# A change to a kernel

A Trainium2 kernel in raw Bass. Each change is traced through the code before it is run; then its result is given, and at the end why.

## The kernel

This version passes the check below. Parts that the changes do not touch are left out, as marked.

~~~python
from contextlib import ExitStack
import numpy as np
import concourse.bass as bass
from concourse import mybir
F32 = mybir.dt.float32
F16 = mybir.dt.float16
BF16 = mybir.dt.bfloat16
I32 = mybir.dt.int32
U32 = mybir.dt.uint32
ALU = mybir.AluOpType
ACT = mybir.ActivationFunctionType
AX = mybir.AxisListType
P = 128
EPS = 1e-5
def at_least(eng, sem, count):
    if isinstance(count, int) and count <= 0:
        return
    eng.wait_ge(sem, count)
def lm_tower(nc, x, table, proj, Wq, bq, Wk, bk, Wv, bv, Wg, bg, We, be, W1, b1, W2, b2, Wp, bp, gamma, beta, out):
    B, S = x.shape
    VOCAB, RANK = table.shape
    D = proj.shape[0]
    G, E = We.shape[0], We.shape[2]
    H = W1.shape[3]
    NT = B * S // P
    TOKENS = NT * P
# ... lines 27 to 32 stand in the diff
    C = 1 + G
    SLOTS = 4
    ROUNDS = -(-(K * TOKENS // P + EX - 1) // SLOTS)
# ... lines 36 to 38 left out
    EARLY = (B - 2) * CB
    FULL = K * TOKENS // P // SLOTS
    assert (CB, RANK, K) == (2, 64, 2) and HC * P == H and S == CB * P
# ... lines 42 to 44 left out
    with ExitStack() as ctx:
        def sb(name, shape, dt=F32):
            return ctx.enter_context(nc.sbuf_tensor(name, shape, dt))
        def sem(name):
            return ctx.enter_context(nc.semaphore(name))
        diff = sb("diff", [P, P])
        ident = sb("ident", [P, P])
        before = sb("before", [P, P], BF16)
# ... lines 53 to 59 left out
        carry = sb("carry", [P, EX, NT])
        row_id = sb("row_id", [P, K, NT])
        dump = sb("dump", [P, ROUNDS, SLOTS])
# ... lines 63 to 73 stand in the diff
        Wp_m = sb("Wp_m", [P, D])
        Wp_r = sb("Wp_r", [DR + EX + 1, D])
        b2_s = sb("b2_s", [EX, D])
        b2T_m = sb("b2T_m", [P, EX])
        b2T_r = sb("b2T_r", [DR, EX])
        b2p = sb("b2p", [EX, D])
# ... lines 80 to 97 stand in the diff
        stats = sb("stats", [P, 2, CB, 6])
        mv = sb("mv", [P, 3, CB, 2])
        ve = sb("ve", [P, 3, CB])
        sd = sb("sd", [P, 3, CB])
        rs = sb("rs", [P, 3, CB])
        tn = sb("tn", [P, 3, CB])
        lg = sb("lg", [P, NT * C, 4])
        runs_known, steps_known, pos_step = (sem(n) for n in ("runs_known", "steps_known", "pos_step"))
        hot_own = sem("hot_own")
        lg_read, experts_counted, experts_mm, tokens_known = (sem(n) for n in (
# ... lines 108 to 121 left out
        both = sb("both", [P, NT, EX], BF16)
# ... lines 123 to 159 left out
        xs_r = [sb(f"xs_r{u}", [DR + 1, P]) for u in range(2)]
        W1_m = [sb(f"W1_m{u}", [P, H]) for u in range(SLOTS)]
        W1_r = [sb(f"W1_r{u}", [DR + 1, H]) for u in range(SLOTS)]
# ... lines 163 to 165 left out
        ys = sb("ys", [P, K, NT, D])
        room = ys[:, 0, :, :].rearrange("p i d -> p (i d)").bitcast(F16)
        hot_lane = room[:, 0:K * NT * P].rearrange("p (m l) -> p m l", l=P)
        hot_tile = room[:, K * NT * P:K * NT * (P + ST)].rearrange("p (m t) -> p m t", t=ST)
        mixT_m = sb("mixT_m", [P, 2, P])
# ... lines 171 to 193 stand in the diff
        ps_tot = pX[1][:, 0:NT * EX].rearrange("p (i e) -> p i e", e=EX)
        ps_inv = pY[0][:, 0:ST]
        ps_expert_row = pY[1][0:1, 0:P]
        ps_experts = pY[1][0:1, 0:STP]
# ... lines 198 to 217 stand in the diff
        lg_ready, lg_exp = sem("lg_ready"), sem("lg_exp")
        picked, counted = sem("picked"), sem("counted")
        hot, hot_t, inv_mm, routed, pool_done, slots_known, ends_known, experts_known, proj_twice = (sem(n) for n in (
            "hot", "hot_t", "inv_mm", "routed", "pool_done", "slots_known", "ends_known", "experts_known", "proj_twice"))
        resid = sem("resid")
        token_copied, dest_copied, pool_passed = sem("token_copied"), sem("dest_copied"), sem("pool_passed")
        tok_in = [sem(f"tok_in{u}") for u in range(SLOTS)]
        w_in = [sem(f"w_in{u}") for u in range(SLOTS)]
        sent = [sem(f"sent{u}") for u in range(SLOTS)]
        xs_mm, xs_ev, up_mm, gelu_done, down_mm, y_ev = (sem(n) for n in (
            "xs_mm", "xs_ev", "up_mm", "gelu_done", "down_mm", "y_ev"))
        moe_done = sem("moe_done")
        ys_in = [sem(f"ys_in{b}") for b in range(B)]
        y1w, mix_done, mixT_mm, mixT_ev, proj_mm, fin_done, fin_out = (sem(n) for n in (
            "y1w", "mix_done", "mixT_mm", "mixT_ev", "proj_mm", "fin_done", "fin_out"))
        var3, sd3, root_step, norm3, z_done, gam_done = (sem(n) for n in (
            "var3", "sd3", "root_step", "norm3", "z_done", "gam_done"))
        W1_e = W1.rearrange("g e d h -> (g e) d h")
        b1_e = b1.rearrange("g e h -> (g e) h")
        W2_e = W2.rearrange("g e (p j) d -> (g e) p (j d)", j=HC)
# ... lines 238 to 246 stand in the diff
        block = ctx.enter_context(nc.Block())
        @block.sync
        def _(sp):
            with nc.allow_non_contiguous_dma(reason="small weights and ids"):
                sp.dma_start(ids[:, :].rearrange("p (b c) -> p b c", c=CB),
# ... lines 252 to 259 stand in the diff
                sp.dma_start(gate_m[:, 1:C, :], we[0:P]).then_inc(gate_in, 16)
                sp.dma_start(gate_r[:, 1:C, :], we[P:D]).then_inc(gate_in, 16)
                sp.dma_start(gate_b[:, 0, :], bg.partition_broadcast(P)).then_inc(gate_in, 16)
                sp.dma_start(gate_b[:, 1:C, :], be.partition_broadcast(P)).then_inc(gate_in, 16)
                sp.dma_start(b2_s[:, :], b2.rearrange("g e d -> (g e) d")).then_inc(b2_in, 16)
                sp.dma_start(Wp_m[:, :], Wp[0:P, :]).then_inc(b2_in, 16)
                sp.dma_start(Wp_r[0:DR, :], Wp[P:D, :]).then_inc(b2_in, 16)
                sp.dma_start(Wp_r[DR + EX:DR + EX + 1, :], bp.rearrange("(a d) -> a d", a=1)).then_inc(tail_in, 16)
                sp.dma_start(gam[:, :], gamma.partition_broadcast(P)).then_inc(tail_in, 16)
                sp.dma_start(bet[:, :], beta.partition_broadcast(P)).then_inc(tail_in, 16)
# ... lines 270 to 276 stand in the diff
                e = sp.value_load(expert[0:1, bass.ds(t, 1)], min_val=0, max_val=EX - 1)
                sp.dma_start(W1_m[u][:, :], W1_e[bass.ds(e, 1), 0:P, :].rearrange("a d h -> (a d) h")).then_inc(w_in[u], 16)
                sp.dma_start(W1_r[u][0:DR, :], W1_e[bass.ds(e, 1), P:D, :].rearrange("a d h -> (a d) h")).then_inc(w_in[u], 16)
                sp.dma_start(W1_r[u][DR:DR + 1, :], b1_e[bass.ds(e, 1), :]).then_inc(w_in[u], 16)
# ... lines 281 to 310 left out
            for b in range(B):
                sp.wait_ge(fin_done, b + 1)
                sp.dma_start(out_b[b], fin[:, CB * b:CB * b + CB, :]).then_inc(fin_out, 16)
            sp.wait_ge(fin_out, 16 * B)
        @block.gpsimd
        def _(pool):
# ... lines 317 to 320 left out
            for i in range(NT):
                pool.indirect_dma_start(emb[:, i, :], None, table, bass.IndirectOffsetOnAxis(
                    ap=ids[:, i:i + 1].bitcast(U32), axis=0)).then_inc(gathered[i // CB], 16)
# ... lines 324 to 330 left out
            pool.wait_ge(tail_in, 48)
            pool.wait_ge(x2_done, B)
            pool.tensor_tensor(h2[:, :, :], h2[:, :, :], bet[:, :].unsqueeze(1).to_broadcast([P, NT, D]),
                               ALU.add).then_inc(resid, 1)
# ... lines 335 to 354 left out
            pool.tensor_scalar(expert_f[:, :], expert_f[:, :], float(EX - 1), None, ALU.min).then_inc(experts_counted, 1)
            pool.wait_ge(steps_known, 1)
            rows = row_id[:, :, :].rearrange("p k i -> p (k i)")
            for m in range(OWN, K * NT):
                pool.tensor_scalar(hot_tile[:, m, :], lane[:, 0:ST], step_of[:, m:m + 1], rows[:, m:m + 1],
                                   ALU.is_equal, ALU.mult).then_inc(hot_t, 1)
            pool.wait_ge(tokens_known, 1)
            pool.wait_ge(x2_out, 16 * B)
# ... lines 363 to 396 left out
            for b in range(B):
                tiles = slice(CB * b, CB * b + CB)
                pool.wait_ge(gam_done, b + 1)
                pool.tensor_tensor(fin[:, tiles, :], fin[:, tiles, :], h2[:, tiles, :], ALU.add).then_inc(fin_done, 1)
        @block.scalar
        def _(act):
            def copy(dst, src, s=None):
                ins = nc.scalar.activation(dst, src, ACT.Copy)
                if s is not None:
                    ins.then_inc(s, 1)
            loads = [0]
            def load_table(function):
                loads[0] += 1
                nc.scalar.activation(idle[:, loads[0]:loads[0] + 1], idle[:, 0:1], function)
# ... lines 411 to 491 stand in the diff
            def body(t, u):
                v = u % 2
                act.wait_ge(up_mm, t + 1)
                at_least(act, down_mm, t - 1)
                nc.scalar.activation(hT[v][:, :], pA[v][:, 0:H], ACT.Gelu).then_inc(gelu_done, 1)
# ... lines 497 to 507 left out
            def scaled(i):
                act.wait_ge(ys_in[i // CB], 16)
                nc.scalar.activation(ys[:, 0, i, :], ys[:, 0, i, :], ACT.Copy, scale=wk[:, 0, i:i + 1]).then_inc(y1w, 1)
# ... lines 511 to 523 left out
            for b in range(B):
                act.wait_ge(var3, b + 1)
                nc.scalar.activation(sd[:, 2, :], ve[:, 2, :], ACT.Sqrt).then_inc(sd3, 1)
# ... lines 527 to 532 left out
                for c in range(CB):
                    nc.scalar.activation(fin[:, CB * b + c, :], ps_y[b % 3][c], ACT.Identity, bias=nm[:, c:c + 1],
                                         scale=rs[:, 2, c:c + 1]).then_inc(z_done, 1)
# ... lines 536 to 538 left out
        def _(dve):
            made = [0]
            def link(ins):
                made[0] += 1
                ins.then_inc(dve_done, 1)
                dve.wait_ge(dve_done, made[0])
            nc.vector.memset(ones[:, :], 1.0)
            nc.vector.memset(carry[:, :, :], 1.0)
            nc.vector.memset(unit[:, :], 1.0)
# ... lines 548 to 554 stand in the diff
            dve.wait_ge(proj_in, 16)
            nc.vector.tensor_copy(proj_s[:, :, 1, :], proj_s[:, :, 0, :]).then_inc(proj_twice, 1)
            nc.vector.tensor_scalar(before[:, :], diff[:, :], 0.0, -1.0, ALU.is_gt, ALU.add).then_inc(masks, 1)
            dve.wait_ge(consts, 2)
            nc.vector.tensor_scalar(step_i[:, 1:2], step_i[:, 0:1], 2, None, ALU.arith_shift_right)
            link(nc.vector.tensor_scalar(step_i[:, 2:3], step_i[:, 0:1], SLOTS - 1, None, ALU.bitwise_and))
            link(nc.vector.tensor_copy(step_f[:, :], step_i[:, 1:3]))
# ... lines 562 to 567 stand in the diff
                link(nc.vector.tensor_tensor(tn[:, n, :], rs[:, n, :], ve[:, n, :], ALU.mult))
                return nc.vector.tensor_tensor(tn[:, n, :], tn[:, n, :], sd[:, n, :], ALU.add)
            def rsqrt(n, ready, root, count):
                root_input(n, ready)
                dve.wait_ge(root, count)
                link(nc.vector.reciprocal(rs[:, n, :], sd[:, n, :]))
                link(newton(n))
                link(nc.vector.reciprocal(rs[:, n, :], tn[:, n, :]))
            V = nc.vector
            def probabilities(lo, hi, n):
                rows = slice(C * lo, C * hi)
                N = C * (hi - lo)
                lg_v = lg[:, rows, :].rearrange("p (i c) e -> p i (c e)", c=C)
                dve.wait_ge(logits, hi // CB)
                V.tensor_tensor(lg_v, ps_lg[:, 4 * C * lo:4 * C * hi].rearrange("p (i n) -> p i n", n=4 * C),
                                gate_b[:, :, :].rearrange("p c e -> p (c e)").unsqueeze(1).to_broadcast([P, hi - lo, 4 * C]),
                                ALU.add).then_inc(lg_read, 1)
                dve.wait_ge(lg_read, n)
                link(V.tensor_reduce(r4[:, rows], lg[:, rows, :], AX.X, ALU.max))
                V.tensor_tensor(lx[:, rows, :], lg[:, rows, :], r4[:, rows].unsqueeze(2).to_broadcast([P, N, 4]),
                                ALU.subtract).then_inc(lg_ready, 1)
# ... lines 589 to 593 left out
            def top(chosen, best, prob, n, keys, kbest):
# ... lines 595 to 598 left out
                return V.tensor_tensor(chosen, keys, kbest.unsqueeze(2).to_broadcast([P, n, 4]), ALU.is_equal)
            def pick(lo, hi):
                rows, tiles, n = slice(C * lo, C * hi), slice(lo, hi), hi - lo
                link(top(first_v[:, rows, :], pmax_v[:, rows], pr_v[:, rows, :], C * n, key[:, rows, :], kmax[:, rows]))
                link(V.scalar_tensor_tensor(out=pg2[:, tiles, :], in0=first[:, tiles, 0, :], scalar=-4.0,
                                            in1=pr[:, tiles, 0, :], op0=ALU.mult, op1=ALU.add))
                link(top(second[:, tiles, :], gmax2[:, tiles], pg2[:, tiles, :], n, key[:, 0:n, :], kmax[:, 0:n]))
                for k, group in enumerate((first[:, tiles, 0, :], second[:, tiles, :])):
                    ins = V.tensor_tensor(sel[:, k, tiles, :].rearrange("p i (g e) -> p i g e", g=G),
                                          group.unsqueeze(3).to_broadcast([P, n, G, E]), first[:, tiles, 1:C, :], ALU.mult)
                link(ins)
# ... lines 610 to 648 stand in the diff
            pick(EARLY, NT).then_inc(picked, 1)
            dve.wait_ge(counted, 1)
            link(V.tensor_copy(total[:, :, :], ps_tot.rearrange("p i e -> p e i")))
            link(V.tensor_tensor_scan(upto[:, :, :].rearrange("p e i -> p (e i)"),
                                      carry[:, :, :].rearrange("p e i -> p (e i)"),
                                      total[:, :, :].rearrange("p e i -> p (e i)"), 0.0, ALU.mult, ALU.add))
            link(V.tensor_scalar(count_i[:, 0, :], upto[:, :, NT - 1], float(P - 1), None, ALU.add))
            link(V.tensor_scalar(count_i[:, 1, :], count_i[:, 0, :], 7, None, ALU.arith_shift_right))
            link(V.tensor_copy(tiles_e[:, :], count_i[:, 1, :]))
            link(V.tensor_tensor_scan(end_e[:, :], unit[:, :], tiles_e[:, :], 0.0, ALU.mult, ALU.add))
            link(V.tensor_tensor(base_e[:, :], end_e[:, :], tiles_e[:, :], ALU.subtract))
            V.tensor_scalar(base_e[:, :], base_e[:, :], float(P), None, ALU.mult).then_inc(ends_known, 1)
# ... lines 661 to 676 left out
            rows = row_id[:, :, :].rearrange("p k i -> p (k i)")
# ... lines 678 to 681 left out
            V.tensor_tensor(beyond[:, :, :], slot_p[:, 0, :].unsqueeze(1).to_broadcast(pairs),
                            run_end[:, :].unsqueeze(2).to_broadcast(pairs), ALU.is_ge).then_inc(pos_step, 1)
            hot_lanes(range(0, 1))
            dve.wait_ge(pos_step, 1)
            V.tensor_tensor(beyond[:, :, :], beyond[:, :, :], run_step[:, :].unsqueeze(2).to_broadcast(pairs),
                            ALU.mult).then_inc(pos_step, 1)
            hot_lanes(range(1, 2))
            dve.wait_ge(pos_step, 2)
            V.tensor_reduce(moved[:, :], beyond[:, :, :].rearrange("p k m -> p m k"), AX.X, ALU.add).then_inc(pos_step, 1)
            hot_lanes(range(2, 3))
            dve.wait_ge(pos_step, 3)
            V.scalar_tensor_tensor(out=step_of[:, :], in0=slot_p[:, 0, :], scalar=float(SLOTS), in1=moved[:, :],
                                   op0=ALU.mult, op1=ALU.add).then_inc(steps_known, 1)
# ... lines 695 to 697 left out
            for q in range(0, OWN, HALF):
                ms = slice(q, q + HALF)
                V.tensor_tensor(hot_tile[:, ms, :], lane[:, 0:ST].unsqueeze(1).to_broadcast([P, HALF, ST]),
                                step_of[:, ms].unsqueeze(2).to_broadcast([P, HALF, ST]), ALU.is_equal).then_inc(hot_own, 1)
                hot_lanes(range(4 + q, 5 + q))
                dve.wait_ge(hot_own, 2 * q // HALF + 1)
                V.tensor_tensor(hot_tile[:, ms, :], hot_tile[:, ms, :],
                                rows[:, ms].unsqueeze(2).to_broadcast([P, HALF, ST]), ALU.mult).then_inc(hot_own, 1)
# ... lines 706 to 727 left out
            def turned(t, v):
                dve.wait_ge(xs_mm, t + 1)
                at_least(dve, up_mm, t - 1)
                V.tensor_copy(xs_m[v][:, :], pX[v][:, 0:P])
                V.tensor_copy(xs_r[v][:, :], pX[v][0:DR + 1, P:2 * P]).then_inc(xs_ev, 1)
            turned(0, 0)
            turned(1, 1)
            def body(t, u, i):
# ... lines 736 to 739 left out
                V.tensor_copy(yo[u][:, :], pY[v][:, 0:D]).then_inc(y_ev, 1)
# ... lines 741 to 751 left out
            def times_gamma(b):
                dve.wait_ge(z_done, CB * b + CB)
                tiles = slice(CB * b, CB * b + CB)
                V.tensor_tensor(fin[:, tiles, :], fin[:, tiles, :], gam[:, :].unsqueeze(1).to_broadcast([P, CB, D]),
                                ALU.mult).then_inc(gam_done, 1)
            def mix(i):
                dve.wait_ge(y1w, i + 1)
                V.scalar_tensor_tensor(out=mixw[:, i, 0:D], in0=ys[:, 1, i, :], scalar=wk[:, 1, i:i + 1],
                                       in1=ys[:, 0, i, :], op0=ALU.mult, op1=ALU.add).then_inc(mix_done, 1)
            for i in range(2 * CB):
                mix(i)
            for b in range(B):
                for c in range(CB):
                    dve.wait_ge(proj_mm, CB * b + c + 1)
                    ins = V.bn_stats(stats[:, 0, c, :], ps_y[b % 3][c])
                link(ins)
                for c in range(CB):
                    ins = V.bn_aggr(mv[:, 2, c, :], stats[:, 0, c, :])
# ... lines 770 to 774 left out
                V.reciprocal(rs[:, 2, :], sd[:, 2, :]).then_inc(root_step, 1)
# ... lines 776 to 782 left out
                V.reciprocal(rs[:, 2, :], tn[:, 2, :]).then_inc(root_step, 1)
                dve.wait_ge(root_step, 3 * b + 3)
                V.scalar_tensor_tensor(out=nm[:, :], in0=mv[:, 2, :, 0], scalar=-1.0, in1=rs[:, 2, :],
                                       op0=ALU.mult, op1=ALU.mult).then_inc(norm3, 1)
            times_gamma(B - 1)
        @block.tensor
        def _(pe):
            def two(out_ap, m_l, m_r, r_l, r_r):
                pe.matmul(out_ap, m_l, r_l, start=True, stop=False)
                return pe.matmul(out_ap, m_r, r_r, start=False, stop=True)
            pe.wait_ge(masks, 2)
            half = ident[0:D // 2, 0:D // 2]
            pe.wait_ge(proj_twice, 1)
# ... lines 796 to 836 stand in the diff
                    mm.then_inc(x2T_mm, 1)
# ... lines 838 to 899 stand in the diff
                pe.wait_ge(hot, m + 1)
                if m < OWN:
                    pe.wait_ge(hot_own, 2 * (m // (OWN // 2)) + 2)
                at_least(pe, hot_t, m + 1 - OWN)
                mm = pe.matmul(ps_inv, hot_lane[:, m, :], hot_tile[:, m, :], start=(m == 0), stop=(m == K * NT - 1))
            mm.then_inc(inv_mm, 1)
            def turn(t, u, loads):
                v = u % 2
                pe.wait_ge(tok_in[u], loads)
                at_least(pe, xs_ev, t - 1)
                pe.transpose(pX[v][:, 0:P], xg[u][:, 0:P], ident[:, :])
                pe.transpose(pX[v][0:DR + 1, P:2 * P], xg[u][:, P:D1], ident[:, :]).then_inc(xs_mm, 1)
            def up(t, u, loads):
# ... lines 913 to 916 left out
                for j in range(HC):
                    mm = two(pA[v][:, j * P:(j + 1) * P], W1_m[u][:, j::HC], W1_r[u][:, j::HC], xs_m[v][:, :], xs_r[v][:, :])
                mm.then_inc(up_mm, 1)
            def down(t, u):
# ... lines 921 to 923 left out
                for j in range(HC):
                    mm = pe.matmul(pY[v][:, 0:D], hT[v][:, j * P:(j + 1) * P], W2_s[u][:, j, :],
                                   start=(j == 0), stop=(j == HC - 1))
                mm.then_inc(down_mm, 1)
# ... lines 928 to 982 left out
~~~

## The check

Each version is built for the chip and then run in the instruction-level simulator with its race detector on. The run must end, and the outputs must be finite and agree with the reference within bounds. A version can fail by a data race, a semaphore race, a deadlock, NaN or inf, wrong values, a read of memory that it has not written, or a refusal by the build. The simulator fills memory that was never written with NaN and refuses most reads of bytes that still belong to an earlier tile.

## Change 1, to the kernel above

~~~diff
--- before.py
+++ after.py
@@ -27,6 +27,7 @@
     CB = S // P
     DR = D - P
     D1 = D + 1
+    R1 = RANK + 1
     EX = G * E
     K = 2
     HC = H // P
@@ -63,11 +64,15 @@
         ids = sb("ids", [P, NT], I32)
         proj_s = sb("proj_s", [D // 2, 2, 2, RANK])
         projT = sb("projT", [P, D])
-        qkv = sb("qkv", [D // 2, 3, 2, D1])
-        AT_m = sb("AT_m", [P, D1])
-        AT_r = sb("AT_r", [DR + 1, D1])
-        WvT_m = sb("WvT_m", [P, D])
-        WvT_r = sb("WvT_r", [DR + 1, D])
+        PcT = sb("PcT", [P, D])
+        Pc = sb("Pc", [D // 2, 2, RANK])
+        pmean = sb("pmean", [P, 8])
+        mean_w = sb("mean_w", [D // 2, D // 2])
+        vkq = sb("vkq", [D // 2, 3, 2, D1])
+        vkqT = sb("vkqT", [D // 2, 3, 2, D])
+        kq = sb("kq", [D // 2, 2, 2, R1])
+        M1T = sb("M1T", [R1, R1])
+        M2 = sb("M2", [R1, D])
         gate_m = sb("gate_m", [P, C, 4])
         gate_r = sb("gate_r", [DR, C, 4])
         gate_b = sb("gate_b", [P, C, 4])
@@ -80,18 +85,13 @@
         gam = sb("gam", [P, D])
         bet = sb("bet", [P, D])
         emb = sb("emb", [P, NT, RANK])
-        lowT = sb("lowT", [P, 2, P])
-        h = sb("h", [P, NT, D])
+        lowT = sb("lowT", [P, B, P])
         h2 = sb("h2", [P, NT, D])
-        xh = sb("xh", [P, 2, CB, D1])
-        xT_m = sb("xT_m", [P, 2, CB * P])
-        xT_r = sb("xT_r", [DR + 1, 2, CB * P])
-        gram_m = sb("gram_m", [P, 2, D1])
-        gram_r = sb("gram_r", [DR + 1, 2, D1])
-        gv_m = sb("gv_m", [P, 2, D])
-        gv_r = sb("gv_r", [DR + 1, 2, D])
-        bb_m = sb("bb_m", [P, 2, D])
-        bb_r = sb("bb_r", [DR + 1, 2, D])
+        lh = sb("lh", [P, 2, CB, R1])
+        lT = sb("lT", [R1, 2, CB * P])
+        gram = sb("gram", [R1, 2, R1])
+        gv = sb("gv", [R1, 2, D])
+        bb = sb("bb", [R1, 2, D])
         x2 = sb("x2", [P, NT, ROW])
         x2T_m = sb("x2T_m", [P, 2, CB * P])
         x2T_r = sb("x2T_r", [DR, 2, CB * P])
@@ -171,23 +171,25 @@
         mixT_r = sb("mixT_r", [DR + EX + 1, 2, P])
         nm = sb("nm", [P, CB])
         idle = sb("idle", [P, 8])
-        fin = h
+        fin = ys[:, 0, :, :]
         pA = [ctx.enter_context(nc.psum_tensor(f"pA{u}", [P, 1024], F32)) for u in range(2)]
         pX = [ctx.enter_context(nc.psum_tensor(f"pX{u}", [P, 512], F32)) for u in range(2)]
         pY = [ctx.enter_context(nc.psum_tensor(f"pY{u}", [P, 512], F32)) for u in range(2)]
         ps_low = pA[0][:, 0:P]
         ps_lg = pA[0][:, P:P + NT * C * 4]
-        ps_h = [pA[0][:, 512:512 + D], pA[1][:, 0:D]]
-        ps_xm = pA[1][:, 512:512 + CB * P]
-        ps_xr = pA[1][0:DR + 1, 512 + CB * P:1024]
-        ps_x2m, ps_x2r = ps_xm, ps_xr[0:DR, :]
-        ps_gm, ps_gr = pX[0][:, 0:D1], pX[0][0:DR + 1, D1:2 * D1]
-        ps_vm, ps_vr = pX[1][:, 0:D], pX[1][0:DR + 1, D:2 * D]
-        ps_bm, ps_br = pY[0][:, 0:D], pY[0][0:DR + 1, D:2 * D]
+        ps_hc = [pA[0][:, 512:512 + D], pX[1][:, 0:D]]
+        ps_lT = pA[1][0:R1, 0:CB * P]
+        ps_x2m, ps_x2r = pA[1][:, 512:512 + CB * P], pA[1][0:DR, 512 + CB * P:1024]
+        ps_g = pX[0][0:R1, 0:R1]
+        ps_v = pX[0][0:R1, P:P + D]
+        ps_b = pY[0][0:R1, 0:D]
         ps_o = pY[1][:, 0:CB * D].rearrange("p (c d) -> p c d", c=CB)
-        ps_am, ps_ar = pX[0][:, 0:D1], pX[0][0:DR + 1, D1:2 * D1]
-        ps_wm, ps_wr = pX[1][:, 0:D], pX[1][0:DR + 1, D:2 * D]
-        ps_pr = pY[0][:, 0:D]
+        ps_pr = pA[1][:, 0:D]
+        ps_mean = pA[1][0:D // 2, 512:512 + RANK]
+        ps_w = [ps[0:D // 2, 0:2 * D].rearrange("p (b n) -> p b n", b=2) for ps in (pX[0], pY[0], pY[1])]
+        ps_m2 = pY[1][0:RANK, 0:D]
+        ps_kq = pY[0][0:D // 2, 0:4 * RANK].rearrange("p (m a r) -> p m a r", m=2, a=2)
+        ps_m1 = pY[1][0:R1, 0:R1]
         ps_2m, ps_2r = pY[0][:, D:D + EX], pY[0][0:DR, D + EX:D + 2 * EX]
         ps_2p = pY[1][0:EX, 0:D]
         ps_rank = pX[0][:, 0:NT * EX].rearrange("p (i e) -> p i e", e=EX)
@@ -198,20 +200,24 @@
         ps_y = [[pY[c][:, 0:D] for c in range(CB)]] + [[pA[u][:, 512 * c:512 * c + D] for c in range(CB)] for u in range(2)]
         ids_in = sem("ids_in")
         gathered = [sem(f"gathered{b}") for b in range(B)]
-        proj_in, qkv_in, gate_in, tail_in, b2_in, b2p_in = (sem(n) for n in (
-            "proj_in", "qkv_in", "gate_in", "tail_in", "b2_in", "b2p_in"))
+        proj_in, vkq_in, gate_in, tail_in, b2_in, b2p_in = (sem(n) for n in (
+            "proj_in", "vkq_in", "gate_in", "tail_in", "b2_in", "b2p_in"))
         consts, idle_set = sem("consts"), sem("idle_set")
         dve_done = sem("dve_done")
         masks = sem("masks")
-        setup_mm, setup_ev = sem("setup_mm"), sem("setup_ev")
+        projT_mm, projT_ev, mean_mm, PcT_done, Pc_done = (sem(n) for n in (
+            "projT_mm", "projT_ev", "mean_mm", "PcT_done", "Pc_done"))
+        vkqT_mm, vkqT_ev, M2_mm, M2_ev, kq_mm, kq_ev, M1_mm, M1_ev, kq_bias = (sem(n) for n in (
+            "vkqT_mm", "vkqT_ev", "M2_mm", "M2_ev", "kq_mm", "kq_ev", "M1_mm", "M1_ev", "kq_bias"))
+        b2T_mm, b2T_ev, b2p_mm, b2p_ev = (sem(n) for n in ("b2T_mm", "b2T_ev", "b2p_mm", "b2p_ev"))
         low_mm, low_ev = sem("low_mm"), sem("low_ev")
-        h_mm, h_ev, h_norm = sem("h_mm"), sem("h_ev"), sem("h_norm")
-        var1, sd1, var2, sd2 = (sem(n) for n in ("var1", "sd1", "var2", "sd2"))
-        xT_mm, xT_ev = sem("xT_mm"), sem("xT_ev")
+        h_mm, h_read, l_done = sem("h_mm"), sem("h_read"), sem("l_done")
+        var12, sd12 = sem("var12"), sem("sd12")
+        lT_mm, lT_ev = sem("lT_mm"), sem("lT_ev")
         gram_mm, gram_ev = sem("gram_mm"), sem("gram_ev")
         gv_mm, gv_ev = sem("gv_mm"), sem("gv_ev")
         bb_mm, bb_ev = sem("bb_mm"), sem("bb_ev")
-        att_mm, h2_done, x2_done = sem("att_mm"), sem("h2_done"), sem("x2_done")
+        att_mm, h2_ev, x2_done = sem("att_mm"), sem("h2_ev"), sem("x2_done")
         x2_out = sem("x2_out")
         x2T_mm, x2T_ev = sem("x2T_mm"), sem("x2T_ev")
         logits = sem("logits")
@@ -238,9 +244,11 @@
         x_store = x_rows.rearrange("(p i) d -> p i d", i=NT)
         y_load = y_rows[0:K * TOKENS, :].rearrange("(k p i) d -> k p i d", k=K, i=NT)
         out_b = out.rearrange("b (p c) d -> b p c d", c=CB)
-        STEPS = B + 2
+        STEPS = B + 3
         def stage(s, off):
             return 0 <= s - off < B
+        def norms(s):
+            return slice(0 if stage(s, 0) else 1, 2 if stage(s, 2) else 1)
         def tiles_in_use(eng):
             eng.wait_ge(experts_known, 1)
             return eng.value_load(tiles_used[0:1, 0:1], min_val=FULL * SLOTS, max_val=ST)
@@ -252,8 +260,10 @@
                              x.rearrange("b (p c) -> p b c", c=CB)).then_inc(ids_in, 16)
                 sp.dma_start(proj_s[:, :, 0, :], proj.rearrange("(p a) r -> p a r", a=2)).then_inc(proj_in, 16)
                 for n, (w, b) in enumerate(((Wv, bv), (Wk, bk), (Wq, bq))):
-                    sp.dma_start(qkv[:, n, :, 0:D], w.rearrange("(p a) d -> p a d", a=2)).then_inc(qkv_in, 16)
-                    sp.dma_start(qkv[:, n, :, D:D1], b.rearrange("(p a o) -> p a o", a=2, o=1)).then_inc(qkv_in, 16)
+                    sp.dma_start(vkq[:, n, :, 0:D], w.rearrange("(p a) d -> p a d", a=2)).then_inc(vkq_in, 16)
+                for n, b in enumerate((bk, bq)):
+                    sp.dma_start(vkq[:, 1 + n, :, D:D1], b.rearrange("(p a o) -> p a o", a=2, o=1)).then_inc(vkq_in, 16)
+                sp.dma_start(M2[RANK:R1, :], bv.rearrange("(a d) -> a d", a=1)).then_inc(vkq_in, 16)
                 we = We.rearrange("g d e -> d g e")
                 sp.dma_start(gate_m[:, 0, :], Wg[0:P, :]).then_inc(gate_in, 16)
                 sp.dma_start(gate_r[:, 0, :], Wg[P:D, :]).then_inc(gate_in, 16)
@@ -270,7 +280,7 @@
             for b in range(B):
                 sp.wait_ge(x2_done, b + 1)
                 sp.dma_start(x_store[:, CB * b:CB * b + CB, :], x2[:, CB * b:CB * b + CB, :]).then_inc(x2_out, 16)
-            sp.wait_ge(setup_ev, 4)
+            sp.wait_ge(b2p_ev, 1)
             sp.dma_start(Wp_r[DR:DR + EX, :], b2p[:, :]).then_inc(b2p_in, 16)
             sp.wait_ge(experts_known, 1)
             def load(t, u):
@@ -411,81 +421,73 @@
             def exponentials(lo, hi):
                 act.wait_ge(lg_ready, 1 if lo == 0 else 2)
                 nc.scalar.activation(lg[:, C * lo:C * hi, :], lx[:, C * lo:C * hi, :], ACT.Exp).then_inc(lg_exp, 1)
-            def halves(rows):
-                return rows.rearrange("q (p a) -> q a p", a=2)
-            def turned(rows):
-                return rows.rearrange("q (a p) -> q a p", a=2)
-            act.wait_ge(setup_mm, 1)
-            copy(halves(projT[:, :]), turned(ps_pr), setup_ev)
+            act.wait_ge(projT_mm, 1)
+            copy(projT[:, :].rearrange("q (p a) -> q a p", a=2), ps_pr.rearrange("q (a p) -> q a p", a=2), projT_ev)
             act.wait_ge(idle_set, 1)
             load_table(ACT.Sqrt)
-            def attention_weights():
-                act.wait_ge(setup_mm, 2)
-                copy(halves(WvT_m[:, :]), turned(ps_wm))
-                copy(halves(WvT_r[:, :]), turned(ps_wr))
-                nc.scalar.activation(AT_m[:, :], ps_am, ACT.Copy, scale=float(D) ** -0.5)
-                nc.scalar.activation(AT_r[:, :], ps_ar, ACT.Copy, scale=float(D) ** -0.5).then_inc(setup_ev, 1)
+            def low_turned(b):
+                act.wait_ge(low_mm, b + 1)
+                copy(lowT[:, b, :], ps_low, low_ev)
+            low_turned(0)
             for s in range(STEPS):
-                if stage(s, 0):
-                    b = s
-                    act.wait_ge(low_mm, b + 1)
-                    at_least(act, h_mm, b - 1)
-                    copy(lowT[:, b % 2, :], ps_low, low_ev)
+                if s == 0:
+                    for m in range(3):
+                        act.wait_ge(vkqT_mm, m + 1)
+                        copy(vkqT[:, m, :, :], ps_w[m], vkqT_ev)
+                if stage(s, 2):
+                    b = s - 2
+                    act.wait_ge(att_mm, b + 1)
+                    copy(h2[:, CB * b:CB * b + CB, :], ps_o, h2_ev)
+                if stage(s, 3):
+                    b = s - 3
+                    act.wait_ge(x2T_mm, b + 1)
+                    at_least(act, logits, b - 1)
+                    copy(x2T_m[:, b % 2, :], ps_x2m)
+                    copy(x2T_r[:, b % 2, :], ps_x2r, x2T_ev)
+                if stage(s, 1):
+                    b = s - 1
+                    act.wait_ge(gram_mm, b + 1)
+                    at_least(act, gv_mm, b - 1)
+                    copy(gram[:, b % 2, :], ps_g, gram_ev)
+                    act.wait_ge(lT_mm, b + 1)
+                    at_least(act, att_mm, b - 1)
+                    copy(lT[:, b % 2, :], ps_lT, lT_ev)
+                if s == 1:
+                    act.wait_ge(M2_mm, 1)
+                    copy(M2[0:RANK, :].rearrange("q (p a) -> q a p", a=2), ps_m2.rearrange("q (a p) -> q a p", a=2), M2_ev)
+                    act.wait_ge(kq_mm, 1)
+                    copy(kq[:, :, :, 0:RANK], ps_kq, kq_ev)
+                if s == B + 1:
+                    exponentials(0, EARLY)
+                    load_table(ACT.Sqrt)
+                if stage(s, 0) or stage(s, 2):
+                    act.wait_ge(var12, s + 1)
+                    ns = norms(s)
+                    nc.scalar.activation(sd[:, ns, :], ve[:, ns, :], ACT.Sqrt).then_inc(sd12, 1)
+                if s == B or s == B + 1:
+                    load_table(ACT.Exp)
                 if stage(s, 1):
                     b = s - 1
                     act.wait_ge(gv_mm, b + 1)
                     at_least(act, bb_mm, b - 1)
-                    copy(gv_m[:, b % 2, :], ps_vm)
-                    copy(gv_r[:, b % 2, :], ps_vr, gv_ev)
-                if s >= B:
-                    load_table(ACT.Exp)
-                if stage(s, 0):
-                    b = s
-                    act.wait_ge(h_mm, b + 1)
-                    for c in range(CB):
-                        copy(h[:, CB * b + c, :], ps_h[c], h_ev)
-                if stage(s, 2):
-                    b = s - 2
-                    act.wait_ge(x2T_mm, b + 1)
-                    at_least(act, logits, b - 1)
-                    copy(x2T_m[:, b % 2, :], ps_x2m)
-                    copy(x2T_r[:, b % 2, :], ps_x2r, x2T_ev)
-                if s == B:
-                    exponentials(0, EARLY)
-                if stage(s, 0):
-                    act.wait_ge(var1, s + 1)
-                    nc.scalar.activation(sd[:, 0, :], ve[:, 0, :], ACT.Sqrt).then_inc(sd1, 1)
-                if s == 0:
-                    attention_weights()
+                    copy(gv[:, b % 2, :], ps_v, gv_ev)
+                if stage(s, -1):
+                    low_turned(s + 1)
+                if s == 1:
+                    act.wait_ge(M1_mm, 1)
+                    nc.scalar.activation(M1T[:, :], ps_m1, ACT.Copy, scale=float(D) ** -0.5).then_inc(M1_ev, 1)
                 if stage(s, 1):
                     b = s - 1
                     act.wait_ge(bb_mm, b + 1)
                     at_least(act, att_mm, b - 1)
-                    copy(bb_m[:, b % 2, :], ps_bm)
-                    copy(bb_r[:, b % 2, :], ps_br, bb_ev)
-                if stage(s, 0):
-                    b = s
-                    act.wait_ge(gram_mm, b + 1)
-                    at_least(act, gv_mm, b - 1)
-                    copy(gram_m[:, b % 2, :], ps_gm)
-                    copy(gram_r[:, b % 2, :], ps_gr, gram_ev)
-                    act.wait_ge(xT_mm, b + 1)
-                    at_least(act, att_mm, b - 1)
-                    copy(xT_m[:, b % 2, :], ps_xm)
-                    copy(xT_r[:, b % 2, :], ps_xr, xT_ev)
-                if s == B:
-                    load_table(ACT.Sqrt)
-                if stage(s, 1):
-                    b = s - 1
-                    act.wait_ge(var2, b + 1)
-                    nc.scalar.activation(sd[:, 1, :], ve[:, 1, :], ACT.Sqrt).then_inc(sd2, 1)
-            act.wait_ge(setup_mm, 3)
+                    copy(bb[:, b % 2, :], ps_b, bb_ev)
+            act.wait_ge(b2T_mm, 1)
             copy(b2T_m[:, :], ps_2m)
-            copy(b2T_r[:, :], ps_2r, setup_ev)
+            copy(b2T_r[:, :], ps_2r, b2T_ev)
             exponentials(EARLY, NT)
             load_table(ACT.Gelu)
-            act.wait_ge(setup_mm, 4)
-            copy(b2p[:, :], ps_2p, setup_ev)
+            act.wait_ge(b2p_mm, 1)
+            copy(b2p[:, :], ps_2p, b2p_ev)
             act.wait_ge(experts_mm, 1)
             copy(expert[:, :], ps_experts)
             copy(tiles_used[:, :], end_e[0:1, EX - 1:EX], experts_known)
@@ -548,7 +550,8 @@
             nc.vector.memset(idle[:, :], 1.0).then_inc(idle_set, 1)
             nc.vector.memset(x2[:, :, D:ROW], 1.0)
             nc.vector.memset(mixw[:, :, D + EX:D + EX + 1], 1.0)
-            link(nc.vector.memset(xh[:, :, :, D:D1], 1.0))
+            nc.vector.memset(mean_w[:, :], 1.0 / D)
+            link(nc.vector.memset(lh[:, :, :, RANK:R1], 1.0))
             nc.vector.memset(carry[:, :, 0:1], 0.0)
             dve.wait_ge(consts, 1)
             nc.vector.tensor_scalar(ident[:, :], diff[:, :], 0.0, None, ALU.is_equal).then_inc(masks, 1)
@@ -562,6 +565,15 @@
             for k in range(1, SLOTS):
                 ins = nc.vector.tensor_scalar(later[:, k - 1:k], step_f[:, 1:2], float(k), None, ALU.is_ge)
             ins.then_inc(masks, 1)
+            dve.wait_ge(projT_ev, 1)
+            link(nc.vector.bn_stats(pmean[:, 0:6], projT[:, :]))
+            link(nc.vector.bn_aggr(pmean[:, 6:8], pmean[:, 0:6]))
+            nc.vector.tensor_scalar(PcT[:, :], projT[:, :], pmean[:, 6:7], None, ALU.subtract).then_inc(PcT_done, 1)
+            dve.wait_ge(mean_mm, 1)
+            nc.vector.tensor_tensor(Pc[:, :, :], proj_s[:, :, 0, :], ps_mean.unsqueeze(1).to_broadcast([D // 2, 2, RANK]),
+                                    ALU.subtract).then_inc(Pc_done, 1)
+            dve.wait_ge(vkq_in, 96)
+            nc.vector.tensor_copy(kq[:, :, :, RANK:R1], vkq[:, 1:3, :, D:D1]).then_inc(kq_bias, 1)
             def root_input(n, ready):
                 nc.vector.tensor_scalar(ve[:, n, :], mv[:, n, :, 1], EPS, 0.25, ALU.add, ALU.mult).then_inc(ready, 1)
             def newton(n):
@@ -610,39 +622,39 @@
                 return V.tensor_tensor(both[:, tiles, :], sel[:, 0, tiles, :], sel[:, 1, tiles, :], ALU.add)
             for s in range(STEPS):
                 if stage(s, 0):
-                    b = s
+                    dve.wait_ge(h_mm, s + 1)
                     for c in range(CB):
-                        dve.wait_ge(h_ev, CB * b + c + 1)
-                        ins = nc.vector.bn_stats(stats[:, 0, c, :], h[:, CB * b + c, :])
-                    link(ins)
-                    nc.vector.bn_aggr(mv[:, 0, 0, :], stats[:, 0, 0, :])
-                    link(nc.vector.bn_aggr(mv[:, 0, 1, :], stats[:, 0, 1, :]))
-                    rsqrt(0, var1, sd1, b + 1)
-                    at_least(dve, xT_mm, b - 1)
-                    for c in range(CB):
-                        ins = nc.vector.tensor_scalar(xh[:, b % 2, c, 0:D], h[:, CB * b + c, :], mv[:, 0, c, 0:1],
-                                                      rs[:, 0, c:c + 1], ALU.subtract, ALU.mult)
-                    ins.then_inc(h_norm, 1)
-                if s == B:
+                        ins = V.bn_stats(stats[:, 0, c, :], ps_hc[c])
+                    ins.then_inc(h_read, 1)
+                    dve.wait_ge(h_read, s + 1)
+                if s == B + 1:
                     dve.wait_ge(gate_in, 96)
                     dve.wait_ge(consts, 9)
                     probabilities(0, EARLY, 1)
-                if stage(s, 1):
-                    b = s - 1
-                    tiles = slice(CB * b, CB * b + CB)
-                    dve.wait_ge(att_mm, b + 1)
-                    nc.vector.tensor_tensor(h2[:, tiles, :], ps_o, h[:, tiles, :], ALU.add).then_inc(h2_done, 1)
-                    dve.wait_ge(h2_done, b + 1)
+                if stage(s, 2):
+                    b = s - 2
+                    dve.wait_ge(h2_ev, b + 1)
                     for c in range(CB):
-                        ins = nc.vector.bn_stats(stats[:, 1, c, :], h2[:, CB * b + c, :])
+                        ins = V.bn_stats(stats[:, 1, c, :], h2[:, CB * b + c, :])
                     link(ins)
+                if stage(s, 0) or stage(s, 2):
+                    ns = norms(s)
+                    for n in range(ns.start, ns.stop):
+                        for c in range(CB):
+                            ins = V.bn_aggr(mv[:, n, c, :], stats[:, n, c, :])
+                    link(ins)
+                    rsqrt(ns, var12, sd12, s + 1)
+                if stage(s, 0):
+                    b = s
+                    at_least(dve, lT_mm, b - 1)
                     for c in range(CB):
-                        ins = nc.vector.bn_aggr(mv[:, 1, c, :], stats[:, 1, c, :])
-                    link(ins)
-                    rsqrt(1, var2, sd2, b + 1)
+                        ins = V.tensor_scalar(lh[:, b % 2, c, 0:RANK], emb[:, CB * b + c, :], rs[:, 0, c:c + 1], None, ALU.mult)
+                    ins.then_inc(l_done, 1)
+                if stage(s, 2):
+                    b = s - 2
                     for c in range(CB):
-                        ins = nc.vector.tensor_scalar(x2[:, CB * b + c, 0:D], h2[:, CB * b + c, :], mv[:, 1, c, 0:1],
-                                                      rs[:, 1, c:c + 1], ALU.subtract, ALU.mult)
+                        ins = V.tensor_scalar(x2[:, CB * b + c, 0:D], h2[:, CB * b + c, :], mv[:, 1, c, 0:1],
+                                              rs[:, 1, c:c + 1], ALU.subtract, ALU.mult)
                     ins.then_inc(x2_done, 1)
             pick(0, EARLY)
             probabilities(EARLY, NT, 2)
@@ -796,41 +808,70 @@
             for a in range(2):
                 mm = pe.transpose(ps_pr[:, a * D // 2:(a + 1) * D // 2],
                                   proj_s[:, a, :, :].rearrange("p c r -> p (c r)"), half)
-            mm.then_inc(setup_mm, 1)
-            pe.wait_ge(setup_ev, 1)
-            def attention_weights():
-                pe.wait_ge(qkv_in, 16 * 6)
-                for a in range(2):
-                    pe.transpose(ps_wm[:, a * D // 2:(a + 1) * D // 2], qkv[:, 0, a, 0:P], half)
-                    pe.transpose(ps_wr[:, a * D // 2:(a + 1) * D // 2], qkv[:, 0, a, P:D1], half)
-                two(ps_am, qkv[:, 1, 0, 0:P], qkv[:, 1, 1, 0:P], qkv[:, 2, 0, :], qkv[:, 2, 1, :])
-                two(ps_ar, qkv[:, 1, 0, P:D1], qkv[:, 1, 1, P:D1], qkv[:, 2, 0, :], qkv[:, 2, 1, :]).then_inc(setup_mm, 1)
+            mm.then_inc(projT_mm, 1)
+            for a in range(2):
+                mm = pe.matmul(ps_mean, mean_w[:, :], proj_s[:, a, 0, :], start=(a == 0), stop=(a == 1))
+            mm.then_inc(mean_mm, 1)
+            def turn_weights():
+                pe.wait_ge(vkq_in, 96)
+                pe.wait_ge(PcT_done, 1)
+                for m in range(3):
+                    for c in range(2):
+                        for a in range(2):
+                            mm = pe.transpose(ps_w[m][:, c, a * D // 2:(a + 1) * D // 2], vkq[:, m, a, c:D:2], half)
+                    mm.then_inc(vkqT_mm, 1)
+            def halves(out_ap, lhsT, rhs):
+                for c in range(2):
+                    mm = pe.matmul(out_ap, lhsT(c), rhs(c), start=(c == 0), stop=(c == 1))
+                return mm
+            def products_of_weights():
+                pe.wait_ge(Pc_done, 1)
+                pe.wait_ge(vkqT_ev, 3)
+                halves(ps_m2, lambda c: Pc[:, c, :], lambda c: vkqT[:, 0, c, :]).then_inc(M2_mm, 1)
+                for m in range(2):
+                    for a in range(2):
+                        mm = halves(ps_kq[:, m, a, :], lambda c: vkqT[:, 1 + m, c, a * D // 2:(a + 1) * D // 2],
+                                    lambda c: Pc[:, c, :])
+                mm.then_inc(kq_mm, 1)
+            def low_turn(b):
+                pe.wait_ge(gathered[b], 16 * CB)
+                at_least(pe, low_ev, b)
+                pe.transpose(ps_low, emb[:, CB * b:CB * b + CB, :].rearrange("p c r -> p (c r)"),
+                             ident[:, :]).then_inc(low_mm, 1)
+            def token_logits(b, c):
+                i = CB * b + c
+                return two(ps_lg[:, i * 4 * C:(i + 1) * 4 * C], x2T_m[:, b % 2, c * P:(c + 1) * P],
+                           x2T_r[:, b % 2, c * P:(c + 1) * P],
+                           gate_m[:, :, :].rearrange("p c e -> p (c e)"), gate_r[:, :, :].rearrange("p c e -> p (c e)"))
+            low_turn(0)
             for s in range(STEPS):
                 if stage(s, 0):
                     b = s
-                    pe.wait_ge(gathered[b], 16 * CB)
-                    at_least(pe, low_ev, b)
-                    pe.transpose(ps_low, emb[:, CB * b:CB * b + CB, :].rearrange("p c r -> p (c r)"),
-                                 ident[:, :]).then_inc(low_mm, 1)
-                if stage(s, 1):
-                    b = s - 1
-                    q = b % 2
-                    pe.wait_ge(gram_ev, b + 1)
-                    at_least(pe, gv_ev, b)
-                    two(ps_vm, gram_m[:, q, 0:P], gram_r[:, q, 0:P], WvT_m[:, :], WvT_r[:, :])
-                    two(ps_vr, gram_m[:, q, P:D1], gram_r[:, q, P:D1], WvT_m[:, :], WvT_r[:, :]).then_inc(gv_mm, 1)
-                if stage(s, 0):
-                    b = s
                     pe.wait_ge(low_ev, b + 1)
-                    at_least(pe, h_ev, CB * b)
+                    if b == 0:
+                        pe.wait_ge(PcT_done, 1)
+                    at_least(pe, h_read, b)
                     for c in range(CB):
-                        mm = pe.matmul(ps_h[c], lowT[c * RANK:(c + 1) * RANK, b % 2, :],
-                                       projT[c * RANK:(c + 1) * RANK, :], start=True, stop=True)
+                        mm = pe.matmul(ps_hc[c], lowT[c * RANK:(c + 1) * RANK, b, :],
+                                       PcT[c * RANK:(c + 1) * RANK, :], start=True, stop=True)
                     mm.then_inc(h_mm, 1)
+                if s == 0:
+                    turn_weights()
                 if stage(s, 2):
                     b = s - 2
+                    q = b % 2
+                    pe.wait_ge(bb_ev, b + 1)
+                    pe.wait_ge(lT_ev, b + 1)
+                    at_least(pe, h2_ev, b)
+                    for c in range(CB):
+                        pe.matmul(ps_o[:, c, :], lT[:, q, c * P:(c + 1) * P], bb[:, q, :], start=True, stop=False)
+                        mm = pe.matmul(ps_o[:, c, :], lowT[c * RANK:(c + 1) * RANK, b, :],
+                                       projT[c * RANK:(c + 1) * RANK, :], start=False, stop=True)
+                    mm.then_inc(att_mm, 1)
+                if stage(s, 3):
+                    b = s - 3
                     pe.wait_ge(x2_done, b + 1)
-                    pe.wait_ge(xT_ev, min(b + 2, B))
+                    at_least(pe, x2T_ev, b)
                     for c in range(CB):
                         pe.transpose(ps_x2m[:, c * P:(c + 1) * P], x2[:, CB * b + c, 0:P], ident[:, :])
                         mm = pe.transpose(ps_x2r[:, c * P:(c + 1) * P], x2[:, CB * b + c, P:D], ident[:, :])
@@ -838,62 +879,61 @@
                 if stage(s, 1):
                     b = s - 1
                     q = b % 2
-                    pe.wait_ge(gv_ev, b + 1)
-                    at_least(pe, bb_ev, b)
-                    two(ps_bm, AT_m[:, 0:P], AT_r[:, 0:P], gv_m[:, q, :], gv_r[:, q, :])
-                    two(ps_br, AT_m[:, P:D1], AT_r[:, P:D1], gv_m[:, q, :], gv_r[:, q, :]).then_inc(bb_mm, 1)
-                if stage(s, 2):
-                    b = s - 2
+                    if b == 0:
+                        pe.wait_ge(vkqT_ev, 1)
+                    pe.wait_ge(l_done, b + 1)
+                    at_least(pe, gram_ev, b)
+                    at_least(pe, gv_ev, b)
+                    for c in range(CB):
+                        mm = pe.matmul(ps_g, lh[:, q, c, :], lh[:, q, c, :], start=(c == 0), stop=(c == CB - 1))
+                    mm.then_inc(gram_mm, 1)
+                    at_least(pe, lT_ev, b)
+                    for c in range(CB):
+                        mm = pe.transpose(ps_lT[:, c * P:(c + 1) * P], lh[:, q, c, :], ident[:, :])
+                    mm.then_inc(lT_mm, 1)
+                if s == 1:
+                    products_of_weights()
+                if stage(s, 3):
+                    b = s - 3
                     if b == 0:
                         pe.wait_ge(gate_in, 96)
                     pe.wait_ge(x2T_ev, b + 1)
+                    pe.wait_ge(low_ev, min(s + 1, B))
                     if b == EARLY // CB:
                         pe.wait_ge(lg_read, 1)
-                    for c in range(CB):
-                        i = CB * b + c
-                        mm = two(ps_lg[:, i * 4 * C:(i + 1) * 4 * C], x2T_m[:, b % 2, c * P:(c + 1) * P],
-                                 x2T_r[:, b % 2, c * P:(c + 1) * P],
-                                 gate_m[:, :, :].rearrange("p c e -> p (c e)"), gate_r[:, :, :].rearrange("p c e -> p (c e)"))
-                    mm.then_inc(logits, 1)
+                    token_logits(b, 0)
                 if stage(s, 1):
                     b = s - 1
-                    q = b % 2
-                    pe.wait_ge(bb_ev, b + 1)
-                    pe.wait_ge(xT_ev, b + 1)
-                    at_least(pe, h2_done, b)
-                    for c in range(CB):
-                        mm = two(ps_o[:, c, :], xT_m[:, q, c * P:(c + 1) * P], xT_r[:, q, c * P:(c + 1) * P],
-                                 bb_m[:, q, :], bb_r[:, q, :])
-                    mm.then_inc(att_mm, 1)
-                if stage(s, 0):
-                    b = s
-                    if s == 0:
-                        attention_weights()
-                        pe.wait_ge(setup_ev, 2)
-                    q = b % 2
-                    pe.wait_ge(h_norm, b + 1)
-                    at_least(pe, gram_ev, b)
-                    for rows, lo, hi in ((ps_gm, 0, P), (ps_gr, P, D1)):
-                        for c in range(CB):
-                            mm = pe.matmul(rows, xh[:, q, c, lo:hi], xh[:, q, c, :], start=(c == 0), stop=(c == CB - 1))
-                    mm.then_inc(gram_mm, 1)
-                    at_least(pe, x2T_ev, b - 1)
-                    for c in range(CB):
-                        pe.transpose(ps_xm[:, c * P:(c + 1) * P], xh[:, q, c, 0:P], ident[:, :])
-                        mm = pe.transpose(ps_xr[:, c * P:(c + 1) * P], xh[:, q, c, P:D1], ident[:, :])
-                    mm.then_inc(xT_mm, 1)
+                    if b == 0:
+                        pe.wait_ge(M2_ev, 1)
+                    pe.wait_ge(gram_ev, b + 1)
+                    pe.matmul(ps_v, gram[:, b % 2, :], M2[:, :], start=True, stop=True).then_inc(gv_mm, 1)
+                if stage(s, 3):
+                    token_logits(s - 3, 1).then_inc(logits, 1)
+                if stage(s, -1):
+                    low_turn(s + 1)
+                if s == 1:
+                    pe.wait_ge(kq_ev, 1)
+                    pe.wait_ge(kq_bias, 1)
+                    halves(ps_m1, lambda a: kq[:, 0, a, :], lambda a: kq[:, 1, a, :]).then_inc(M1_mm, 1)
+                    pe.wait_ge(M1_ev, 1)
+                if stage(s, 1):
+                    b = s - 1
+                    pe.wait_ge(gv_ev, b + 1)
+                    at_least(pe, bb_ev, b)
+                    pe.matmul(ps_b, M1T[:, :], gv[:, b % 2, :], start=True, stop=True).then_inc(bb_mm, 1)
             pe.wait_ge(b2_in, 48)
             pe.wait_ge(bb_ev, B)
             pe.transpose(ps_2m, b2_s[:, 0:P], ident[0:EX, 0:EX])
-            pe.transpose(ps_2r, b2_s[:, P:D], ident[0:EX, 0:EX]).then_inc(setup_mm, 1)
-            pe.wait_ge(setup_ev, 3)
-            pe.wait_ge(h2_done, B)
-            two(ps_2p, b2T_m[:, :], b2T_r[:, :], Wp_m[:, :], Wp_r[0:DR, :]).then_inc(setup_mm, 1)
+            pe.transpose(ps_2r, b2_s[:, P:D], ident[0:EX, 0:EX]).then_inc(b2T_mm, 1)
+            pe.wait_ge(b2T_ev, 1)
+            pe.wait_ge(h2_ev, B)
+            two(ps_2p, b2T_m[:, :], b2T_r[:, :], Wp_m[:, :], Wp_r[0:DR, :]).then_inc(b2p_mm, 1)
             pe.wait_ge(picked, 1)
             chosen = both[:, :, :].rearrange("p i e -> p (i e)")
             pe.matmul(ps_rank.rearrange("p i e -> p (i e)"), before[:, :], chosen, start=True, stop=True)
             pe.matmul(ps_tot.rearrange("p i e -> p (i e)"), ones[:, :], chosen, start=True, stop=True).then_inc(counted, 1)
-            pe.wait_ge(setup_ev, 4)
+            pe.wait_ge(b2p_ev, 1)
             pe.wait_ge(experts_counted, 1)
             pe.transpose(ps_expert_row, expert_f[:, :], ident[:, :]).then_inc(experts_mm, 1)
             for m in range(K * NT):
~~~

### Trace

1. Hunks in order.
- Constants: adds `R1 = RANK + 1` = 65.
- SBUF: drops `qkv`, `AT_*`, `WvT_*`, `h`, `xh`, `xT_*`, `gram_*`, `gv_*`, `bb_*`; adds `PcT`, `Pc`, `pmean`, `mean_w`, `vkq`, `vkqT`, `kq`, `M1T`, `M2`, `lh`, `lT`, `gram`, `gv`, `bb`; `lowT` gets B slots.
- `fin` becomes `ys[:, 0, :, :]`; the PSUM views are remapped.
- Semaphores: `setup_*` is split per product; `var12`, `sd12`, `h_read`, `l_done`, `h2_ev` are new.
- `STEPS = B + 3`, `norms(s)`.
- SP: six DMAs on `vkq_in`, one into `M2[RANK:R1]`; waits on `b2p_ev`.
- ACT, DVE and PE loops are rewritten in rank space.

2. Bank map. pA[0] bank 0: `ps_low`, `ps_lg`. pA[0] bank 1: `ps_hc[0]`. pA[1] bank 0: `ps_pr`, `ps_lT`. pA[1] bank 1: `ps_mean`, `ps_x2m/r`. pX[0]: `ps_g`, `ps_v`, `ps_w[0]`. pX[1]: `ps_hc[1]`. pY[0]: `ps_w[1]`, `ps_kq`, `ps_b`. pY[1]: `ps_w[2]`, `ps_m2`, `ps_m1`, `ps_o`. D is not printed. The passing code fits `2 * D1` in 512 columns, so D ≤ 255 and `ps_w` (2D), `ps_v` (P + D) and `ps_kq` (256) fit.

3. Counts. `vkq_in` gets 3 + 2 + 1 = 6 DMAs, 96 in all, and both waits ask for the full 96. `vkq[:, 0, :, D:D1]` is never written. Reads are `c:D:2` and `vkq[:, 1:3, :, D:D1]`, which avoid it. `var12`/`sd12` rise at s = 0..B+1, one each, matching `s + 1`.

4. The attention group on `ps_o[:, c, :]`. The first matmul is `lT[:, q, ...]` with `bb[:, q, :]`, K = 65 from partition 0, `start=True`. With 65 rows it occupies the full array height. The second is `lowT[c * RANK:(c + 1) * RANK, b, :]` with `projT[c * RANK:...]`, K = 64, `start=False`. For c = 0 the operands start at partition 0. For c = 1 they start at partition 64, so the tile's row position is 64. All four matmuls write bank pY[1], all quadrants, with no wait between them.

5. Is that a collision? The Trainium skill, "PSUM — Partial Sum Buffer", says different row tiles may not access one bank at the same time and software must synchronise them. It records the collision for different row tiles of one tiling mode. The two 64-row matmuls are at rows 0 (c = 0) and 64 (c = 1), with only the 65-row `start=True` matmul of c = 1 between them and no semaphore. The 65-row matmul overlaps the rows of both. The Trainium skill, "TensorE: Matmul & The Clock Gate", says matmuls start and end in program order and that concurrency arises from distinct row groups. The middle matmul shares row groups with each neighbour, so physically it separates them. No semaphore orders the row-0 write against the row-64 write, however. The kernel puts the other row-tiled pair, `ps_hc[0]` and `ps_hc[1]`, in two banks. This suspicion stays open as a possible bank conflict.

6. Written-bits in `ps_o`. The c = 0 group is finished before the c = 1 `start=True` clears the bank's bits, so the sums survive. On pX[0], the `ps_g` group (two matmuls) completes before the `ps_v` start.

7. pX[0] across engines. The `ps_g` write for b waits `gram_ev ≥ b` and `gv_ev ≥ b`, and for b = 0 `vkqT_ev ≥ 1`. The `ps_v` write waits `gram_ev ≥ b + 1`. ACT reads `ps_v` after `gv_mm`. Closed by those waits.

8. pA[0] bank 0. `token_logits(b, 0)` at step s waits `low_ev ≥ min(s + 1, B)`, which covers the last read of `ps_low` issued so far. `low_turn(s + 1)` follows `token_logits(.., 1)`. The next logits come at s + 1 behind `low_ev ≥ s + 2`. DVE reads `ps_lg` at s = B+1 after `logits ≥ EARLY // CB` = B−2. Batch B−3 is issued at s = B, and batch B−2 at s = B+1 waits `lg_read ≥ 1`. The last `low_turn` is at s = B−2. ACT's last `ps_low` read is covered, since PE waited `low_ev ≥ B` before the logits that DVE waits on.

9. pA[1]. `ps_lT` (b = 0) overwrites `ps_pr`. PE waited `PcT_done`, which follows `projT_ev`. `ps_mean` is read by DVE before `Pc_done`, which PE waits at s = 1, ahead of `ps_x2m` at s = 3. `mean_w` is memset before the `masks` increments on DVE, and PE waits `masks ≥ 2`, so it is ordered through DVE's `link` wait on the following `lh` memset. `proj_s[:, a, 0, :]` is covered by `proj_twice`.

10. pY[0] and pY[1]. `products_of_weights` waits `vkqT_ev ≥ 3`. `ps_m1` is written after `M2_ev` (b = 0 wait). `ps_o` at s = 2 comes after `M1_ev`. `ps_b` (b = 0) comes after `kq_ev`. `ps_2p` waits `h2_ev ≥ B`, and `ps_2m` waits `bb_ev ≥ B`. After the loop `ps_tot` on pX[1] follows `picked`, later than all `h_read`.

11. Deadlock, s = 1. PE runs `h_mm` 2 (needs `low_ev` 2, which ACT gives at s = 0 after `low_turn(1)`), gram (needs `l_done` 1), lT, M2, kq, gv (needs `M2_ev`, `gram_ev`), `low_turn(2)`, M1, bb. ACT runs gram, lT, M2, kq, sqrt (`var12` 2 needs `h_mm` 2), gv, low, M1T, bb. The orders agree. At s = 0, ACT waits `vkqT_mm` before the sqrt, and PE supplies it without needing `l_done`. At s = B+1, DVE's `probabilities` waits `lg_exp`, probably in lines 589–593, which are left out. ACT's `exponentials` precedes its `var12` wait. The `h2_ev` copy precedes both. PE issues x2T for batch B−2 and gram is no longer staged. ACT's x2T copy precedes `exponentials` and needs `x2T_mm` B−1, which needs `x2_done` B−1 from DVE s = B. No cycle.

12. SBUF reuse. `lh` slot b%2 waits `lT_mm ≥ b − 1`, which follows gram of b−2. DVE reads `emb`, ordered by gathered → `low_mm` → `low_ev` → `h_mm`. `lT`, `bb`, `gram` and `gv` each wait for their reader two batches back. For `ve`, DVE waits `sd12` before the next write. For `sd`, ACT waits the next `var12`, which follows linked reads. `stats[:, 0]` is read after `h_read`. `mv`/`rs` are rewritten after `x2`/`lh` read them: at s ≤ B−1 the `h_read` wait intervenes, and later a `link` does.

13. `fin` over `ys[:, 0]`. ACT writes tile i after `norm3`, which follows `proj_mm` → `mixT` → `mix_done`, so `mix(i)` has read it. Other tiles occupy disjoint bytes. The lines 511–535 and 770–782 are partly left out.

14. Values. `PcT` subtracts each row's mean over D, so `ps_hc` is the centred h with the same variance. `lh = [emb·rs, 1]` satisfies xh = Pc·l. `ps_mean` sums both halves with weight 1/D. In `vkqT[p, m, c, (a, p')]`, the input index is 2p + c, matching `Pc[:, c, :]`. `M2` is un-permuted on copy, and its bias row is in natural order. `kq` rows match `vkq` bias rows. M1 = Kᵀ·Q as before. The residual is `lowT`·`projT`. The algebra matches. Operands at 65 partitions start at 0 and are legal. SBUF use shrinks.

15. Weighing. Semaphore counts, bank hand-offs between engines, first writes and algebra all close. The riskiest new access is the row-64 accumulation into `ps_o`, step 5. It has no semaphore, but the 65-row `start=True` matmul lies between the two half-height writes and overlaps both. A bank conflict remains possible but is not shown by the printed lines. The forecast is a pass, with a PSUM race as the main alternative.

Verdict before the run: it passes the check (chance of passing: 57 in 100).

### Result

The version failed with a data race.

~~~text
PsumBankConflict: PSUM bank conflict (core 0): PE WRITE(pY1) and the earlier PE WRITE(pY1) both use PSUM bank 7, partitions 0-31, and nothing orders them: the earlier instruction is PE instruction #45 and engine PE is only synchronized with PE instructions through #41. PSUM collision: two Tensor Engine matmuls from different row tiles (stationary operands at SBUF partitions 0 and 64, tiling mode 64x128) write the same PSUM bank quadrant (partitions 0-127 and 0-127) without ordering. The PE array runs different row tiles of one tiling mode concurrently; on trn2 this is NRT error 1004 (PSUM_COLLISION) at 4 or more fp32 columns per matmul and silently wrong sums at 1-2 columns.
Prior Instruction I-2845 :  PE Matmult out=[dt.float32@pY1_set:[[512, 128], [1, 192]]] in=[dt.float32@projT_set:[[192, 64], [1, 192]], dt.float32@lowT_set:[[1024, 64], [1, 128]]] start_tensor_calc=False stop_tensor_calc=True tile_size=(64, 128) tile_position=(0, 0) 
Current Instruction I-2847 :  PE Matmult out=[dt.float32@pY1_set+192:[[512, 128], [1, 192]]] in=[dt.float32@projT_set+12288:[[192, 64], [1, 192]], dt.float32@lowT_set+65536:[[1024, 64], [1, 128]]] start_tensor_calc=False stop_tensor_calc=True tile_size=(64, 128) tile_position=(64, 0)  update:S[att_mm]++1
~~~

## Why change 1 failed

Another version passed the same check. Against the failing version:

~~~diff
--- before.py
+++ after.py
@@ -183,7 +183,7 @@
         ps_g = pX[0][0:R1, 0:R1]
         ps_v = pX[0][0:R1, P:P + D]
         ps_b = pY[0][0:R1, 0:D]
-        ps_o = pY[1][:, 0:CB * D].rearrange("p (c d) -> p c d", c=CB)
+        ps_o = [pY[1][:, 0:D], pY[0][:, 2 * P:2 * P + D]]
         ps_pr = pA[1][:, 0:D]
         ps_mean = pA[1][0:D // 2, 512:512 + RANK]
         ps_w = [ps[0:D // 2, 0:2 * D].rearrange("p (b n) -> p b n", b=2) for ps in (pX[0], pY[0], pY[1])]
@@ -437,7 +437,8 @@
                 if stage(s, 2):
                     b = s - 2
                     act.wait_ge(att_mm, b + 1)
-                    copy(h2[:, CB * b:CB * b + CB, :], ps_o, h2_ev)
+                    copy(h2[:, CB * b, :], ps_o[0])
+                    copy(h2[:, CB * b + 1, :], ps_o[1], h2_ev)
                 if stage(s, 3):
                     b = s - 3
                     act.wait_ge(x2T_mm, b + 1)
@@ -864,8 +865,8 @@
                     pe.wait_ge(lT_ev, b + 1)
                     at_least(pe, h2_ev, b)
                     for c in range(CB):
-                        pe.matmul(ps_o[:, c, :], lT[:, q, c * P:(c + 1) * P], bb[:, q, :], start=True, stop=False)
-                        mm = pe.matmul(ps_o[:, c, :], lowT[c * RANK:(c + 1) * RANK, b, :],
+                        pe.matmul(ps_o[c], lT[:, q, c * P:(c + 1) * P], bb[:, q, :], start=True, stop=False)
+                        mm = pe.matmul(ps_o[c], lowT[c * RANK:(c + 1) * RANK, b, :],
                                        projT[c * RANK:(c + 1) * RANK, :], start=False, stop=True)
                     mm.then_inc(att_mm, 1)
                 if stage(s, 3):
@@ -920,14 +921,13 @@
                 if stage(s, 1):
                     b = s - 1
                     pe.wait_ge(gv_ev, b + 1)
-                    at_least(pe, bb_ev, b)
+                    at_least(pe, h2_ev, b)
                     pe.matmul(ps_b, M1T[:, :], gv[:, b % 2, :], start=True, stop=True).then_inc(bb_mm, 1)
             pe.wait_ge(b2_in, 48)
-            pe.wait_ge(bb_ev, B)
+            pe.wait_ge(h2_ev, B)
             pe.transpose(ps_2m, b2_s[:, 0:P], ident[0:EX, 0:EX])
             pe.transpose(ps_2r, b2_s[:, P:D], ident[0:EX, 0:EX]).then_inc(b2T_mm, 1)
             pe.wait_ge(b2T_ev, 1)
-            pe.wait_ge(h2_ev, B)
             two(ps_2p, b2T_m[:, :], b2T_r[:, :], Wp_m[:, :], Wp_r[0:DR, :]).then_inc(b2p_mm, 1)
             pe.wait_ge(picked, 1)
             chosen = both[:, :, :].rearrange("p i e -> p (i e)")
~~~

The residual matmul `pe.matmul(ps_o[:, c, :], lowT[c * RANK:(c + 1) * RANK, b, :], projT[...], start=False, stop=True)` has K = 64. Its stationary operand starts at partition 0 for c = 0 (I-2845, `tile_position=(0, 0)`) and at partition 64 for c = 1 (I-2847, `tile_position=(64, 0)`). With `ps_o = pY[1][:, 0:CB * D]` both write one bank, columns 0-191 and 192-383, partitions 0-127. The waits on `bb_ev`, `lT_ev` and `h2_ev` all precede the `c` loop, so PE is synchronised only through #41 while the earlier write is #45.

The rule comes from the message and from the Trainium skill, "PSUM — Partial Sum Buffer": different row tiles of one tiling mode may not write one bank and quadrant at once, at any columns, and software must order them. The earlier kernel's row-tiled pair, `ps_h`, sat in two banks.

The repair cures it: `ps_o[1]` moves to `pY[0]`, columns 256-447, so each row tile has its own bank. Since `ps_b`, `ps_2m` and `ps_2r` share that bank, their waits become `h2_ev`, whose copies follow the `bb_ev` copy on ScalarE.

The skill page records error 1004 when such writes overlap. Whether the 65-row matmul between them prevents overlap on a chip is not run.

The trace in hindsight. Step 5 named the exact pair, cited the rule and noted "No semaphore orders the row-0 write against the row-64 write". Just before that note it had weakened its own finding: "The middle matmul shares row groups with each neighbour, so physically it separates them." That was assumed. The cited tensor page gives program order for starts and ends, which still allows overlap.

Step 15 erred outright: "A bank conflict remains possible but is not shown by the printed lines." The printed lines show all of it: one bank in `ps_o = pY[1][:, 0:CB * D]`, operands at partitions 0 and 64, no wait inside the `c` loop. The split of `ps_hc` over two banks, seen in step 5, pointed the same way. An unordered pair that breaks a stated rule, under a race detector, called for a forecast of failure. The bank map and counts in steps 2 and 3 recount correctly, and D = 192 fits step 2's bound.

To carry over. When matmuls whose operands start at different partitions, such as `lowT[c * RANK:(c + 1) * RANK]`, are added to an accumulation, check that different row tiles of one tiling mode write different PSUM banks or quadrants, or have a semaphore wait or an explicit drain between the writes. Another matmul issued between them is not such a wait.
